# A change to a kernel

A Trainium2 kernel in Tile for eight cores. Each change is traced through the code before it is run; then its result is given, and at the end why.

## The reference

~~~python
import numpy as np
import jax
import jax.numpy as jnp
def _softmax(x, axis=-1):
    return jax.nn.softmax(x, axis=axis)
def _gelu(x):
    return jax.nn.gelu(x, approximate=True)
def _silu(x):
    return jax.nn.silu(x)
def _sigmoid(x):
    return jax.nn.sigmoid(x)
def _layernorm(x, axis=-1, eps=1e-05):
    m = jnp.mean(x, axis=axis, keepdims=True)
    v = jnp.var(x, axis=axis, keepdims=True)
    return (x - m) / jnp.sqrt(v + eps)
def _scatter_add(tgt, idx, src, axis=0):
    return tgt.at[idx].add(src)
def _segment_sum(src, seg, n):
    return jax.ops.segment_sum(src, seg, n)
kernel_name = 'mk_adaln_d1_jaxref_r8_cdbb3a'
def setup_float32(seed: int=0):
    np.random.seed(seed)
    _w = jnp.asarray
    def _L0_attn_setup():
        import jax, jax.numpy as jnp
        import numpy as np
        B, S, HID, QK, H = (2, 256, 256, 256, 16)
        DK, DV = (QK // H, HID // H)
        EPS = 1e-05
        key = jax.random.key(0)
        ks = jax.random.split(key, 8)
        sd = 1.0 / np.sqrt(HID)
        inp = {'x': jax.random.normal(ks[0], (B, S, HID), jnp.float32), 'wq': jax.random.normal(ks[1], (HID, QK), jnp.float32) * sd, 'bq': jnp.zeros((QK,), jnp.float32), 'wk': jax.random.normal(ks[2], (HID, QK), jnp.float32) * sd, 'bk': jnp.zeros((QK,), jnp.float32), 'wv': jax.random.normal(ks[3], (HID, HID), jnp.float32) * sd, 'bv': jnp.zeros((HID,), jnp.float32), 'wg': jax.random.normal(ks[4], (HID, HID), jnp.float32) * sd, 'bg': jnp.zeros((HID,), jnp.float32), 'wo': jax.random.normal(ks[5], (HID, HID), jnp.float32) * sd, 'bo': jnp.zeros((HID,), jnp.float32), 'gn_w': jnp.ones((HID,), jnp.float32), 'gn_b': jnp.zeros((HID,), jnp.float32), 'gamma': 1.0 - jnp.exp(jnp.linspace(-np.log(32.0), -np.log(512.0), H)).astype(jnp.float32)}
        return inp
    _L0_attn_in = _L0_attn_setup()
    def _L0_ffn_setup():
        import jax, jax.numpy as jnp
        import numpy as np
        NUM_EXPERTS = 8
        TOP_K = 2
        EMB = 256
        MLP = 512
        B, S = (4, 128)
        key = jax.random.key(0)
        ks = jax.random.split(key, 5)
        scale_x = 1.0
        return {'x': jax.random.normal(ks[0], (B, S, EMB), dtype=jnp.float32), 'gate_kernel': jax.random.normal(ks[1], (EMB, NUM_EXPERTS), dtype=jnp.float32) / np.sqrt(EMB), 'w0_kernel': jax.random.normal(ks[2], (NUM_EXPERTS, EMB, MLP), dtype=jnp.float32) / np.sqrt(EMB), 'w1_kernel': jax.random.normal(ks[3], (NUM_EXPERTS, EMB, MLP), dtype=jnp.float32) / np.sqrt(EMB), 'wo_kernel': jax.random.normal(ks[4], (NUM_EXPERTS, MLP, EMB), dtype=jnp.float32) / np.sqrt(MLP)}
    _L0_ffn_in = _L0_ffn_setup()
    _L0_c = _w((lambda *s: np.random.randn(*s).astype(np.float32) * 0.05)(4, 256))
    _L0_wmod = _w((lambda *s: np.random.randn(*s).astype(np.float32) * 0.05)(256, 6 * 256) * 256 ** (-0.5))
    _d = {'L0_attn_x': _L0_attn_in['x'], 'L0_attn_wq': _L0_attn_in['wq'], 'L0_attn_bq': _L0_attn_in['bq'], 'L0_attn_wk': _L0_attn_in['wk'], 'L0_attn_bk': _L0_attn_in['bk'], 'L0_attn_wv': _L0_attn_in['wv'], 'L0_attn_bv': _L0_attn_in['bv'], 'L0_attn_wg': _L0_attn_in['wg'], 'L0_attn_bg': _L0_attn_in['bg'], 'L0_attn_wo': _L0_attn_in['wo'], 'L0_attn_bo': _L0_attn_in['bo'], 'L0_attn_gn_w': _L0_attn_in['gn_w'], 'L0_attn_gn_b': _L0_attn_in['gn_b'], 'L0_attn_gamma': _L0_attn_in['gamma'], 'L0_ffn_gate_kernel': _L0_ffn_in['gate_kernel'], 'L0_ffn_w0_kernel': _L0_ffn_in['w0_kernel'], 'L0_ffn_w1_kernel': _L0_ffn_in['w1_kernel'], 'L0_ffn_wo_kernel': _L0_ffn_in['wo_kernel'], 'L0_c': _L0_c, 'L0_wmod': _L0_wmod}
    _x0 = _d['L0_attn_x']
    _d['L0_attn_x'] = jax.random.normal(jax.random.fold_in(jax.random.key(0), 1), (4, 512, 256), dtype=_x0.dtype)
    del _x0
    return _d
def reference_float32(L0_attn_x, L0_attn_wq, L0_attn_bq, L0_attn_wk, L0_attn_bk, L0_attn_wv, L0_attn_bv, L0_attn_wg, L0_attn_bg, L0_attn_wo, L0_attn_bo, L0_attn_gn_w, L0_attn_gn_b, L0_attn_gamma, L0_ffn_gate_kernel, L0_ffn_w0_kernel, L0_ffn_w1_kernel, L0_ffn_wo_kernel, L0_c, L0_wmod):
    def _L0_attn_ref(x, wq, bq, wk, bk, wv, bv, wg, bg, wo, bo, gn_w, gn_b, gamma):
        import jax, jax.numpy as jnp
        import numpy as np
        B, S, HID, QK, H = (2, 256, 256, 256, 16)
        DK, DV = (QK // H, HID // H)
        EPS = 1e-05
        b, s, hid = x.shape
        h = gamma.shape[0]
        dk = wq.shape[1] // h
        dv = hid // h
        q = (x @ wq + bq).reshape(b, s, h, dk).transpose(0, 2, 1, 3)
        k = (x @ wk + bk).reshape(b, s, h, dk).transpose(0, 2, 1, 3)
        v = (x @ wv + bv).reshape(b, s, h, dv).transpose(0, 2, 1, 3)
        idx = jnp.arange(s)
        diff = idx[:, None] - idx[None, :]
        expn = jnp.maximum(diff, 0).astype(x.dtype)
        dmask = jnp.where(diff >= 0, gamma[:, None, None] ** expn, 0.0)
        scores = jnp.einsum('bhnd,bhmd->bhnm', q, k) * dmask
        ret = jnp.einsum('bhnm,bhmv->bhnv', scores, v)
        mean = ret.mean(axis=(2, 3), keepdims=True)
        var = ((ret - mean) ** 2).mean(axis=(2, 3), keepdims=True)
        norm = (ret - mean) * jax.lax.rsqrt(var + EPS)
        norm = norm * gn_w.reshape(h, dv)[None, :, None, :] + gn_b.reshape(h, dv)[None, :, None, :]
        ro = norm.transpose(0, 2, 1, 3).reshape(b, s, hid)
        gate = jax.nn.silu(x @ wg + bg)
        out = gate * ro @ wo + bo
        return out
    def _L0_ffn_ref(x, gate_kernel, w0_kernel, w1_kernel, wo_kernel):
        import jax, jax.numpy as jnp
        import numpy as np
        NUM_EXPERTS = 8
        TOP_K = 2
        EMB = 256
        MLP = 512
        B, S = (4, 128)
        gate_logits = jnp.einsum('bsd,de->bse', x, gate_kernel)
        top_k_weights, top_k_indices = jax.lax.top_k(gate_logits, TOP_K)
        top_k_weights = jax.nn.softmax(top_k_weights.astype(jnp.float32), axis=-1).astype(x.dtype)
        one_hot = jax.nn.one_hot(top_k_indices, NUM_EXPERTS, dtype=x.dtype)
        combine = jnp.einsum('bsk,bske->bse', top_k_weights, one_hot)
        h0 = jnp.einsum('bsd,edm->bsem', x, w0_kernel)
        h1 = jnp.einsum('bsd,edm->bsem', x, w1_kernel)
        inter = jax.nn.silu(h0) * h1
        out = jnp.einsum('bse,bsem,emd->bsd', combine, inter, wo_kernel)
        return out
    x = L0_attn_x
    mod = (_silu(L0_c) @ L0_wmod).reshape(L0_c.shape[0], 6, 1, -1)
    sa, ca, ga, sb, cb, gb = (mod[:, 0], mod[:, 1], mod[:, 2], mod[:, 3], mod[:, 4], mod[:, 5])
    ga = (2 * (ga >= 0) - 1) * jnp.maximum(jnp.abs(ga), 0.25)
    gb = (2 * (gb >= 0) - 1) * jnp.maximum(jnp.abs(gb), 0.25)
    h = _layernorm(x, axis=-1) * (1 + ca) + sa
    x = x + ga * _L0_attn_ref(h, L0_attn_wq, L0_attn_bq, L0_attn_wk, L0_attn_bk, L0_attn_wv, L0_attn_bv, L0_attn_wg, L0_attn_bg, L0_attn_wo, L0_attn_bo, L0_attn_gn_w, L0_attn_gn_b, L0_attn_gamma)
    h = _layernorm(x, axis=-1) * (1 + cb) + sb
    x = x + gb * _L0_ffn_ref(h, L0_ffn_gate_kernel, L0_ffn_w0_kernel, L0_ffn_w1_kernel, L0_ffn_wo_kernel)
    return x
_drawn_inputs = setup_float32
def setup_float32(seed=0):
    import zlib
    import numpy as np
    out = dict(_drawn_inputs(seed))
    spreads = {'L0_attn_bq': (0.0, 0.45),
     'L0_attn_bk': (0.0, 0.39),
     'L0_attn_bv': (0.0, 0.381),
     'L0_attn_bg': (0.0, 0.438),
     'L0_attn_bo': (0.0, 0.286),
     'L0_attn_gn_w': (1.0, 0.2),
     'L0_attn_gn_b': (0.0, 0.416)}
    factors = {}
    for name, (base, spread) in spreads.items():
        noise = np.random.default_rng([zlib.crc32(name.encode()), seed]).standard_normal(out[name].shape)
        drawn = base * np.exp(spread * noise) if base else spread * noise
        out[name] = jnp.asarray(drawn.astype(out[name].dtype))
    for name, factor in factors.items():
        out[name] = (out[name] * factor).astype(out[name].dtype)
    return out
def setup_inputs():
    return {k: jnp.asarray(v).astype(jnp.bfloat16) for k, v in setup_float32(0).items()}
def reference(**inputs):
    out = reference_float32(**{k: v.astype(jnp.float32) for k, v in inputs.items()})
    return jax.tree.map(lambda v: v.astype(jnp.bfloat16), out)
~~~

## The kernel

This version passes the check below. Parts that the changes do not touch are left out, as marked.

~~~python
import concourse.bass as bass
import concourse.tile as tile
from concourse import mybir
from concourse.libnrt import (
    PhysicalAddress,
    get_dma_mask_from_physical,
    logical_to_physical_core_id,
)
F32 = mybir.dt.float32
BF = mybir.dt.bfloat16
I32 = mybir.dt.int32
U32 = mybir.dt.uint32
ALU = mybir.AluOpType
ACT = mybir.ActivationFunctionType
ENG = mybir.EngineType
EPS = 1e-5
C = 96
def input_shard_spec():
    b = ("core_a", "core_b")
    spec = {"L0_attn_x": (b, None, None), "L0_c": (b, None)}
    for n in ("wq", "wk", "wv", "wg"):
        spec["L0_attn_" + n] = (None, "hbm")
    for n in ("bq", "bk", "bv", "bg", "gn_w", "gn_b", "gamma"):
        spec["L0_attn_" + n] = ("hbm",)
    return spec
def kernel(tc, ins, outs):
    nc = tc.nc
    A = {k.replace("L0_", "").replace("attn_", "").replace("ffn_", "f_"): v[:] for k, v in ins.items()}
# ... lines 29 to 31 left out
    with (
        tc.sbuf_pool(name="cst", bufs=1) as cst,
        tc.sbuf_pool(name="wts", bufs=1) as wts,
        tc.sbuf_pool(name="act", bufs=1) as act,
        tc.sbuf_pool(name="rot", bufs=2) as rot,
    ):
        def wview(n):
            return A[n].rearrange("(k p) n -> p k n", p=128)
        g8 = cst.tile([8, 1], BF, name="g8")
        nc.gpsimd.dma_start(g8[:], A["gamma"].rearrange("(h o) -> h o", o=1), allow_slow_non_contiguous=True)
        GGr = act.tile([128, 2, 256], BF, name="GGr")
        abr = act.tile([128, 2], F32, name="abr")
        F = act.tile([128, 8, 512], BF, name="F")
        Fz = F[:].rearrange("p r n -> p (r n)").bitcast(U32)
        nc.vector.memset(Fz[:, 0:1024], 0)
        nc.gpsimd.memset(Fz[:, 1024:2048], 0)
        with tc.collective(replica_groups=[list(range(8))], shared_outs=[GGr[:], abr[:], F[:]], sems=6) as cc:
            with (
# ... lines 50 to 52 left out
            ):
                ps2cm = tc.psum_pool(name="ps2", bufs=1)
                ps2 = ps2cm.__enter__()
                cT = cst.tile([128, 2], BF, name="cT")
                nc.scalar.dma_start(cT[:], A["c"].rearrange("o (k p) -> p (o k)", p=128), allow_slow_non_contiguous=True)
                wmod = wts.tile([128, 2, 1536], BF, name="wmod")
                wmv = A["wmod"].rearrange("(k p) n -> p k n", p=128)
                nc.scalar.dma_start(wmod[:, :, 0:512], wmv[:, :, 0:512])
                xb = act.tile([128, 4, 256], BF, name="xb")
                xv = A["x"][0].rearrange("(t p) d -> p t d", p=128)
                for h in range(2):
                    nc.sync.dma_start(xb[:, 2 * h:2 * h + 2, :], xv[:, 2 * h:2 * h + 2, :])
                wqT = wts.tile([128, 2, 128], BF, name="wqT")
                wkv = wts.tile([128, 2, 256], BF, name="wkv")
                wgT = wts.tile([128, 2, 128], BF, name="wgT")
                nc.sync.dma_start(wkv[:, :, 0:128], wview("wk"))
                tz = cst.tile([8, 256], BF, name="tz")
                z8 = cst.tile([8, 128], F32, name="z8")
                td = nc.dram_tensor("tdecay", [8, 256], BF)
                D = cst.tile([128, 8, 128], BF, name="D")
                nc.vector.memset(tz[:], 0.0)
                nc.vector.memset(tz[:, 127:128], 1.0)
                nc.vector.memset(z8[:], 0.0)
                zr = cst.tile([128, 128], F32, name="zr")
                brow = cst.tile([128, 256], BF, name="brow")
                ones = cst.tile([128, 128], BF, name="ones")
                cols = cst.tile([128, 6], BF, name="cols")
                colf = cst.tile([128, 6], F32, name="colf")
                gsrc = A["gamma"]
                def colload(eng, i, n):
                    eng.dma_start(cols[:, i:i + 1], A[n].rearrange("(p o) -> p o", o=1), allow_slow_non_contiguous=True)
                ident = cst.tile([128, 128], BF, name="ident")
                flip = cst.tile([128, 128], BF, name="flip")
                mhalf = cst.tile([128, 2], F32, name="mhalf")
                epsr = cst.tile([128, 1], F32, name="epsr")
                bob = cst.tile([128, 256], BF, name="bob")
                nc.vector.memset(ones[:], 1.0)
                nc.vector.memset(flip[:], 1.0)
                nc.vector.memset(ident[:], 1.0)
                nc.vector.memset(mhalf[:], -0.5)
                nc.vector.memset(epsr[:], 0.0)
                nc.vector.memset(brow[:].bitcast(U32), 0)
                nc.vector.memset(bob[:].bitcast(U32), 0)
                nc.gpsimd.affine_select(out=flip[:], in_=flip[:], pattern=[[1, 128]], compare_op=ALU.is_equal,
                                        fill=0.0, base=-127, channel_multiplier=1)
                st = act.tile([128, 4, 6], F32, name="st")
                mv = act.tile([128, 4, 2], F32, name="mv")
                rs = act.tile([128, 4], F32, name="rs")
                xn = act.tile([128, 4, 256], BF, name="xn")
                def lnstat(t):
                    nc.vector.bn_stats(st[:, t, :], xb[:, t, :])
                    nc.vector.bn_aggr(mv[:, t, :], st[:, t, :])
                def lnrstd(h):
                    ts = slice(2 * h, 2 * h + 2)
                    nc.vector.tensor_scalar(rs[:, ts], mv[:, ts, 1], EPS, None, ALU.add)
                    nc.gpsimd.tensor_tensor(rs[:, ts], rs[:, ts], mhalf[:], ALU.pow)
                lnstat(0)
                lnstat(1)
                lnrstd(0)
                nc.gpsimd.affine_select(out=ident[:], in_=ident[:], pattern=[[1, 128]], compare_op=ALU.is_equal,
                                        fill=0.0, base=0, channel_multiplier=-1)
                nc.vector.tensor_tensor_scan(tz[:, 128:256], g8[:, 0:1].to_broadcast([8, 128]), z8[:], 1.0, ALU.mult, ALU.add)
                colload(nc.sync, 0, "bq")
                colload(nc.sync, 1, "bk")
                nc.sync.dma_start(cols[:, 2:3], bass.AP(gsrc.tensor, gsrc.offset, [[1, 8], [0, 16], [1, 1]]),
                                  allow_slow_non_contiguous=True)
                nc.sync.dma_start(td[:], tz[:])
                nc.sync.dma_start(wqT[:], wview("wq"))
                nc.sync.dma_start(wkv[:, :, 128:256], wview("wv"))
                nc.sync.dma_start(brow[0:1, 0:128], A["bk"].rearrange("(o n) -> o n", o=1))
                nc.sync.dma_start(brow[0:1, 128:256], A["bv"].rearrange("(o n) -> o n", o=1))
                tda = td[:]
                for g in range(2):
                    nc.sync.dma_start(D[:, 4 * g:4 * g + 4, :], bass.AP(tda.tensor, tda.offset + g * 1024, [[1, 128], [256, 4], [1, 128]]))
                nc.sync.dma_start(wgT[:], wview("wg"))
                nc.sync.dma_start(wmod[:, :, 512:1536], wmv[:, :, 512:1536])
                wo = wts.tile([128, 2, 256], BF, name="wo")
                nc.sync.dma_start(wo[:, 0, :], A["wo"][bass.ds(hh * 128, 128), :])
                nc.sync.dma_start(wo[:, 1, :], A["wo"][bass.ds(128 - hh * 128, 128), :])
                xo = act.tile([128, 2, 256], BF, name="xo")
                nc.sync.dma_start(xo[:], A["x"][0, bass.ds(hh * 256, 256), :].rearrange("(t p) d -> p t d", p=128))
                w0 = wts.tile([128, 8, 2, 512], BF, name="w0")
                w1 = wts.tile([128, 8, 2, 512], BF, name="w1")
                w2 = wts.tile([128, 8, 4, 256], BF, name="w2")
                gk = wts.tile([128, 2, 8], BF, name="gk")
                nc.sync.dma_start(bob[0:1, :], A["bo"].rearrange("(o n) -> o n", o=1))
                nc.sync.dma_start(gk[:], A["f_gate_kernel"].rearrange("(k p) n -> p k n", p=128))
                def wload(e):
                    nc.sync.dma_start(w0[:, e], A["f_w0_kernel"][e].rearrange("(k p) n -> p k n", p=128))
                    nc.sync.dma_start(w1[:, e], A["f_w1_kernel"][e].rearrange("(k p) n -> p k n", p=128))
                    nc.sync.dma_start(w2[:, e], A["f_wo_kernel"][e].rearrange("(k p) n -> p k n", p=128))
                for e in range(2):
                    wload(e)
                ipar = cst.tile([128, 2], I32, name="ipar")
                nc.gpsimd.iota(ipar[:], pattern=[[0, 2]], base=0, channel_multiplier=1)
                vb = act.tile([128, 4, 8 * 128 + 128], BF, name="vb")
                GG = act.tile([128, 2, 2, 256], BF, name="GG")
                ob = act.tile([128, 512], BF, name="ob")
                x1 = act.tile([128, 2, 256], F32, name="x1")
                sc = cst.tile([128, 2], BF, name="sc")
                nc.scalar.activation(sc[:], cT[:], ACT.Silu)
                for h in (1, 0):
                    nc.scalar.activation(vb[:, 2 * h:2 * h + 2, :].rearrange("p c n -> p (c n)").bitcast(F32), epsr[:, 0:1].to_broadcast([128, 1152]), ACT.Copy)
                nc.gpsimd.memset(zr[:], 0.0)
                lnstat(2)
                mpar = cst.tile([128, 2], F32, name="mpar")
                bd = cst.tile([128, 128], BF, name="bd")
                bda = cst.tile([128, 128], F32, name="bda")
                tri = cst.tile([128, 128], BF, name="tri")
                itc = cst.tile([128, C], BF, name="itc")
                it8 = cst.tile([128, 8], U32, name="it8")
                scb = cst.tile([128, 2, 128], BF, name="scb")
                modc = cst.tile([128, 8], F32, name="modc")
                def sel(t, v):
                    nc.gpsimd.memset(t[:], v)
                    tv = t[:].rearrange("p (a b) -> p a b", b=16)
                    nc.gpsimd.affine_select(out=tv, in_=tv, pattern=[[-16, 8], [0, 16]], compare_op=ALU.is_ge,
                                            fill=0.0, base=0, channel_multiplier=1)
                    nc.gpsimd.affine_select(out=tv, in_=tv, pattern=[[16, 8], [0, 16]], compare_op=ALU.is_ge,
                                            fill=0.0, base=15, channel_multiplier=-1)
                def vdiag(c):
                    return vb[:, c, 0:8 * 144].rearrange("p (h x) -> p h x", x=144)[:, :, 0:16]
                dk8 = D[:, :, 127]
                Dq = cst.tile([128, 128], F32, name="Dq")
                g128 = Dq[:, 127:128]
                bqe = cst.tile([128, 2], F32, name="bqe")
                hT = act.tile([128, 2, 512], BF, name="hT")
                qeo = act.tile([128, 2, 512], BF, name="qeo")
                qd = act.tile([128, 512], BF, name="qd")
                kT = act.tile([128, 512], BF, name="kT")
                kd = act.tile([128, 3, 128], BF, name="kd")
                sb_ = act.tile([128, 3, 128], BF, name="sb_")
                st2 = act.tile([128, 4, 6], F32, name="st2")
                gab = act.tile([128, 512], F32, name="gab")
                gsg = act.tile([128, 512], F32, name="gsg")
                wos = wts.tile([128, 2, 256], BF, name="wos")
                bog = act.tile([128, 256], BF, name="bog")
                pr = ps1.tile([128, 512], F32, name="pr")
                am = [rot.tile([128, 8, 128], BF, name="am%d" % c, tag="am") for c in range(4)]
                s3 = [rot.tile([128, 512], BF, name="s3%d" % c, tag="s3") for c in range(4)]
                hs_ = [slice(0, 256), slice(256, 512)]
                def warm(n):
                    for i in range(n):
                        nc.tensor.matmul(pr[:, 0:256].rearrange("p (a n) -> p a n", a=2), ones[:],
                                         ones[:].unsqueeze(1).to_broadcast([128, 2, 128]), start=True, stop=True)
                def modcols(j0, offs):
                    pm = pp.tile([128, 4], F32, name="pm%d" % j0, tag="pp")
                    for j, off in enumerate(offs):
                        for k in range(2):
                            nc.tensor.matmul(pm[:, j:j + 1], wmod[:, k, off:off + 128], sc[:, k:k + 1],
                                             start=(k == 0), stop=(k == 1))
                    return pm
                def modcols_evac(j0, pm):
                    nc.vector.tensor_copy(modc[:, j0:j0 + 2], pm[:, 0:2])
                    nc.vector.tensor_scalar_add(modc[:, j0 + 2:j0 + 4], pm[:, 2:4], 1.0)
                def norm(h):
                    for u in (2 * h, 2 * h + 1):
                        nc.vector.tensor_scalar(xn[:, u, :], xb[:, u, :], mv[:, u, 0:1], rs[:, u:u + 1], ALU.subtract, ALU.mult)
                def transp(h):
                    pt = [pp.tile([128, 256], F32, name="pt%d%d" % (h, k), tag="pp") for k in range(2)]
                    for k in range(2):
                        for t in range(2):
                            nc.tensor.matmul(pt[k][:, t * 128:(t + 1) * 128], xn[:, 2 * h + t, k * 128:(k + 1) * 128], flip[:], start=True, stop=True)
                    nc.scalar.activation(hT[:, 0, hs_[h]], pt[0][:], ACT.Identity, bias=modc[:, 0:1], scale=modc[:, 2:3])
                    nc.vector.tensor_scalar(hT[:, 1, hs_[h]], pt[1][:], modc[:, 3:4], modc[:, 1:2], ALU.mult, ALU.add)
                def rev(a):
                    return bass.AP(a.tensor, a.offset + 127, [list(a.ap[0]), [128, 2], [-1, 128]])
                def projk(h):
                    pk = pp.tile([128, 256], F32, name="pk%d" % h, tag="pp")
                    for k in range(2):
                        nc.tensor.matmul(pk[:], wkv[:, k, 0:128], hT[:, k, hs_[h]], start=(k == 0), stop=(k == 1))
                    nc.vector.tensor_scalar(kT[:, hs_[h]], pk[:], colf[:, 1:2], None, ALU.add)
                def projq(h):
                    pq = pp.tile([128, 256], F32, name="pq%d" % h, tag="pp")
                    for k in range(2):
                        nc.tensor.matmul(pq[:].rearrange("p (c n) -> p c n", c=2), wqT[:, k, :], rev(hT[:, k, hs_[h]]), start=(k == 0), stop=(k == 1))
                    for par in range(2):
                        nc.scalar.activation(qeo[:, par, hs_[h]], pq[:], ACT.Identity, bias=bqe[:, par:par + 1], scale=mpar[:, par:par + 1])
                    return pq
                def qdec(h, pq):
                    n0 = 1 - h
                    nc.vector.scalar_tensor_tensor(qd[:, h * 256 + n0 * 128:h * 256 + 256].rearrange("p (c n) -> p c n", n=128),
                                                   pq[:, n0 * 128:256].rearrange("p (c n) -> p c n", n=128),
                                                   colf[:, 0:1], Dq[:].unsqueeze(1).to_broadcast([128, 2 - n0, 128]), ALU.add, ALU.mult)
                def projkv(c):
                    pkv = pp.tile([128, 256], F32, name="pkv%d" % c, tag="pp")
                    o = 0 if c < 3 else 128
                    for k in range(2):
                        nc.tensor.matmul(pkv[:, o:256], hT[:, k, c * 128:(c + 1) * 128], wkv[:, k, o:256], start=(k == 0), stop=False)
                    nc.tensor.matmul(pkv[:, o:256], ones[:], brow[:, o:256], start=False, stop=True)
                    nc.scalar.activation(vdiag(c), pkv[:, 128:256].rearrange("p (h x) -> p h x", x=16), ACT.Copy)
                    if c < 3:
                        nc.vector.tensor_tensor(kd[:, c, :].rearrange("p (h x) -> p h x", x=16), pkv[:, 0:128].rearrange("p (h x) -> p h x", x=16),
                                                dk8.unsqueeze(2).to_broadcast([128, 8, 16]), ALU.mult)
                def projg(h):
                    pg = pp.tile([128, 256], F32, name="pg%d" % h, tag="pp")
                    for k in range(2):
                        nc.tensor.matmul(pg[:].rearrange("p (c n) -> p c n", c=2), wgT[:, k, :], rev(hT[:, k, hs_[h]]), start=(k == 0), stop=(k == 1))
                    nc.scalar.activation(GG[:, h, 1, :], pg[:], ACT.Silu, bias=colf[:, 3:4])
                def state(c):
                    pu = pp.tile([128, 128], F32, name="pu%d" % c, tag="pp")
                    nc.tensor.matmul(pu[:], kd[:, c, :], vdiag(c), start=True, stop=True)
                    if c == 0:
                        nc.vector.tensor_tensor(sb_[:, 0, :], pu[:], bd[:], ALU.mult)
                    else:
                        um = rot.tile([128, 128], F32, name="um")
                        nc.vector.tensor_tensor(um[:], pu[:], bd[:], ALU.mult)
                        nc.vector.scalar_tensor_tensor(sb_[:, c, :], sb_[:, c - 1, :], g128, um[:], ALU.mult, ALU.add)
                def scores(c):
                    cs = slice(c * 128, (c + 1) * 128)
                    pA = ps2.tile([128, 2, 512], F32, name="psA%d" % c, tag="sA")
                    pB = ps2.tile([128, 2, 512], F32, name="psB%d" % c, tag="sB")
                    for i in range(4):
                        r = slice(32 * i, 32 * i + 32)
                        nc.tensor.matmul((pA, pB)[i // 2][:, i % 2, 0:256].rearrange("p (a n) -> p a n", a=2), kT[r, cs], qeo[r, :, cs], start=True, stop=True,
                                         tile_position=(32 * i, 0))
                    return pA, pB
                def maskA(c, pA):
                    nc.vector.tensor_tensor(am[c][:, 0:4, :].rearrange("p (i a) n -> p i (a n)", a=2), pA[:, :, 0:256],
                                            D[:, 0:4, :].rearrange("p (i a) n -> p i (a n)", a=2), ALU.mult)
                def maskB(c, pB, h0=4):
                    b = (h0 - 4) // 2
                    nc.scalar.activation(s3[c][:, b * 256:].rearrange("p (i m) -> p i m", i=2 - b), pB[:, b:2, 0:256], ACT.Copy)
                    nc.gpsimd.tensor_tensor(am[c][:, h0:8, :].rearrange("p a n -> p (a n)"), s3[c][:, b * 256:], D[:, h0:8, :].rearrange("p a n -> p (a n)"), ALU.mult)
                def retn(c):
                    cs = slice(c * 128, (c + 1) * 128)
                    if c:
                        nc.tensor.matmul(pr[:, cs], sb_[:, c - 1, :], qd[:, cs], start=True, stop=False)
                    for h in range(8):
                        nc.tensor.matmul(pr[:, cs], vb[:, c, h * 128:(h + 1) * 128], am[c][:, h, :], start=(c == 0 and h == 0), stop=(h == 7))
                    nc.vector.bn_stats(st2[:, c, :], pr[:, cs])
                def sqmean(a, b):
                    s3v = st2[:, a:b, :].rearrange("p c (h s) -> p (c h) s", s=3)
                    nc.vector.scalar_tensor_tensor(s3v[:, :, 0], s3v[:, :, 1], 64.0, s3v[:, :, 1], ALU.mult, ALU.mult)
                    if a == 0:
                        nc.vector.tensor_scalar(st2[:, 0, 0:1], st2[:, 0, 0:1], 512.0 * EPS, None, ALU.add)
                def gprod(a, b):
                    h = a // 2
                    g = slice(a % 2 * 128, a % 2 * 128 + (b - a) * 128)
                    nc.vector.tensor_tensor(GG[:, h, 0, g], pr[:, a * 128:b * 128], GG[:, h, 1, g], ALU.mult)
                def modrow(g):
                    gs = slice(g * 256, g * 256 + 256)
                    off = (512, 1280)[g]
                    pgm = pp.tile([128, 256], F32, name="pgm%d" % g, tag="pp")
                    for k in range(2):
                        nc.tensor.matmul(pgm[:], scb[:, k, :], wmod[:, k, off:off + 256], start=(k == 0), stop=(k == 1))
                    nc.scalar.activation(gab[:, gs], pgm[:], ACT.Abs, scale=2.0)
                    nc.scalar.activation(gsg[:, gs], pgm[:], ACT.Copy)
                def modrow_sign(g, part=None):
                    gs = slice(g * 256, g * 256 + 256)
                    if part != 1:
                        nc.vector.tensor_scalar(gsg[:, gs], gsg[:, gs], 0.0, 0.5, ALU.is_ge, ALU.subtract)
                    if part != 0:
                        nc.vector.scalar_tensor_tensor(gab[:, gs], gab[:, gs], 0.5, gsg[:, gs], ALU.max, ALU.mult)
                warm(12)
                norm(0)
                modcols_evac(0, modcols(0, (0, 128, 256, 384)))
                warm(4)
                lnstat(3)
                lnrstd(1)
                colload(nc.gpsimd, 3, "bg")
                colload(nc.gpsimd, 4, "gn_w")
                colload(nc.gpsimd, 5, "gn_b")
                sel(bd, 1.0)
                transp(0)
                nc.vector.tensor_scalar(ipar[:], ipar[:], 4, 1, ALU.logical_shift_right, ALU.bitwise_and)
                nc.vector.tensor_copy(mpar[:, 1:2], ipar[:, 0:1])
                nc.vector.tensor_scalar(mpar[:, 0:1], mpar[:, 1:2], -1.0, 1.0, ALU.mult, ALU.add)
                nc.vector.tensor_copy(colf[:, 0:3], cols[:, 0:3])
                nc.vector.tensor_scalar(bqe[:], mpar[:], colf[:, 0:1], None, ALU.mult)
                warm(3)
                projk(0)
                pq0 = projq(0)
                norm(1)
                transp(1)
                nc.vector.tensor_tensor_scan(Dq[:], colf[:, 2:3].to_broadcast([128, 128]), zr[:], 1.0, ALU.mult, ALU.add)
                qdec(0, pq0)
                warm(3)
# ... lines 331 to 345 left out
                retn(0)
                nc.vector.tensor_copy(scb[:], sc[:].unsqueeze(2).to_broadcast([128, 2, 128]))
                projkv(2)
                state(1)
                nc.vector.tensor_copy(colf[:, 3:6], cols[:, 3:6])
                nc.scalar.activation(bda[:], bd[:], ACT.Copy, scale=1.0 / 8192.0)
                p3 = scores(3)
                maskB(3, p3[1], 6)
# ... lines 354 to 359 left out
                projg(0)
                nc.gpsimd.iota(it8[:], pattern=[[1, 8]], base=0, channel_multiplier=0, allow_small_or_imprecise_dtypes=True)
                nc.gpsimd.iota(itc[:], pattern=[[1, C]], base=1, channel_multiplier=0, allow_small_or_imprecise_dtypes=True)
                nc.gpsimd.memset(tri[:], 1.0)
                nc.gpsimd.affine_select(out=tri[:], in_=tri[:], pattern=[[1, 128]], compare_op=ALU.is_ge,
                                        fill=0.0, base=0, channel_multiplier=-1)
                nc.gpsimd.memset(bog[:].bitcast(U32), 0)
                retn(2)
                projg(1)
                modrow(0)
                gprod(0, 2)
                ps2cm.__exit__(None, None, None)
                ps3cm = tc.psum_pool(name="ps3", bufs=1)
                ps3 = ps3cm.__enter__()
                pas = [ps3.tile([128, 256], F32, name="pa%d" % t)[:] for t in range(2)]
                pxt = [ps3.tile([128, 256], F32, name="pxt%d" % k)[:] for k in range(2)]
# ... lines 376 to 381 left out
                pst = pp.tile([128, 24], F32, name="pst", tag="pp")
# ... lines 383 to 391 left out
                ab = act.tile([128, 4], F32, name="ab")
                gm = act.tile([128, 3], F32, name="gm")
                def pair(dst, src, sem):
                    for arm in tc.SwitchCoreId([ENG.Pool]):
                        peer = arm.logical ^ 1
                        pp_ = logical_to_physical_core_id(peer, arm.node_id_4)
                        pa = PhysicalAddress.from_phys(pp_, node_id=arm.node_id_4)
                        mask = get_dma_mask_from_physical(arm.pa.phys, pp_)
                        cc.remote_dma(dst, src(peer % 2), remote_sem=sem, pid=pa.pnc, routing_id=pa.rid, dma_engine_mask=mask)
                        if sem is cc.sems[1]:
                            for sm, d in ((cc.sems[0], GGr), (sem, abr)):
                                cc.wait_inc(sm, bin(mask).count("1"), acquire=[d[:]])
                pair(GGr[:], lambda q: GG[:, q, :, :], cc.sems[0])
                nc.vector.tensor_reduce(gm[:], pst[:].rearrange("p (c s) -> p s c", s=3), mybir.AxisListType.X, ALU.add)
                nc.vector.scalar_tensor_tensor(ab[:, 3:4], gm[:, 1:2], -4096.0, gm[:, 1:2], ALU.mult, ALU.mult)
                nc.vector.scalar_tensor_tensor(ab[:, 2:3], gm[:, 0:1], gm[:, 2:3], ab[:, 3:4], ALU.add, ALU.add)
                nc.gpsimd.tensor_tensor(ab[:, 2:3], ab[:, 2:3], mhalf[:, 0:1], ALU.pow)
                gks = wts.tile([128, 2, 8], BF, name="gks")
                sbb = wts.tile([128, 2, 128], BF, name="sbb")
                rc = act.tile([128, 2, 8], F32, name="rc")
                nc.vector.tensor_scalar(ab[:, 3:4], gm[:, 1:2], -64.0, None, ALU.mult)
                modrow_sign(0, 1)
                nc.vector.tensor_tensor(gks[:], gk[:], modc[:, 6:8].unsqueeze(2).to_broadcast([128, 2, 8]), ALU.mult)
                nc.vector.tensor_tensor(ab[:, 0:1], ab[:, 2:3], colf[:, 4:5], ALU.mult)
                nc.vector.scalar_tensor_tensor(ab[:, 1:2], ab[:, 3:4], ab[:, 0:1], colf[:, 5:6], ALU.mult, ALU.add)
                pair(abr[:], lambda q: ab[:, 0:2], cc.sems[1])
                for j in range(2):
                    nc.gpsimd.tensor_tensor(wos[:, j, :], wo[:, j, :], gab[:, 0:256], ALU.mult)
                nc.vector.tensor_copy(sbb[:], modc[:, 4:6].unsqueeze(2).to_broadcast([128, 2, 128]))
                nc.vector.tensor_tensor(bog[0:1, :], bob[0:1, :], gab[0:1, 0:256], ALU.mult)
                prc = pp.tile([128, 2, 8], F32, name="prc", tag="pp")
                for k in range(2):
# ... lines 424 to 427 left out
                Gn = act.tile([128, 2, 256], BF, name="Gn")
                gb_ = act.tile([128, 2, 256], BF, name="gb")
                GGf = GG[:].rearrange("p h j n -> p (h j n)")
                def gnorm(i, raw, gate, v):
                    nc.vector.tensor_scalar(gb_[:, i, :], gate, v[:, 1:2], None, ALU.mult)
                    nc.vector.scalar_tensor_tensor(Gn[:, i, :], raw, v[:, 0:1], gb_[:, i, :], ALU.mult, ALU.add)
                gnorm(0, GGf[:, bass.ds(hh * 512, 256)], GGf[:, bass.ds(hh * 512 + 256, 256)], ab)
                for t in range(2):
                    nc.tensor.matmul(pas[t], ones[:], bog[:], start=False, stop=False)
                for k in range(2):
                    nc.tensor.matmul(pxt[k].rearrange("p (a n) -> p a n", a=2), bog[:, kbs[k]],
                                     ones[:].unsqueeze(1).to_broadcast([128, 2, 128]), start=False, stop=False)
                nc.vector.tensor_copy(rc[:], prc[:])
                nc.gpsimd.memset(w0[0:1, 2:8, 0, 0:1], 0.0)
                for e in range(2, 8):
                    wload(e)
                pl = pp.tile([128, 2, 8], F32, name="pl", tag="pp")
                st3 = act.tile([128, 2, 6], F32, name="st3")
                mv3 = act.tile([128, 2, 2], F32, name="mv3")
                rs3 = act.tile([128, 2], F32, name="rs3")
                nmr = act.tile([128, 2], F32, name="nmr")
                xn2 = act.tile([128, 2, 256], BF, name="xn2")
                x1T = act.tile([128, 2, 256], BF, name="x1T")
                lg = act.tile([128, 2, 8], F32, name="lg")
                mc = act.tile([128, 2, 8], F32, name="mc")
# ... lines 453 to 457 left out
                for t in range(2):
                    nc.tensor.matmul(pas[t], Gn[:, 1, kbs[t]], wos[:, 1, :], start=False, stop=True)
                    nc.vector.bn_stats(st3[:, t, :], pas[t])
                for k in range(2):
                    nc.tensor.matmul(pxt[k], wos[:, 1, kbs[k]], Gn[:, 1, :], start=False, stop=True)
# ... lines 463 to 465 left out
                for t in range(2):
                    nc.vector.bn_aggr(mv3[:, t, :], st3[:, t, :])
                nc.vector.tensor_scalar(rs3[:], mv3[:, :, 1], EPS, None, ALU.add)
                nc.gpsimd.tensor_tensor(rs3[:], rs3[:], mhalf[:], ALU.pow)
                nc.vector.tensor_tensor(mc[:], rc[:, 0:1, :].to_broadcast([128, 2, 8]), mv3[:, :, 0:1].to_broadcast([128, 2, 8]), ALU.mult)
                warm(2)
                modrow_sign(1, 0)
# ... lines 473 to 475 left out
                nc.vector.tensor_tensor(lg[:], pl[:], mc[:], ALU.subtract)
                nc.vector.tensor_tensor(lg[:], lg[:], rs3[:].unsqueeze(2).to_broadcast([128, 2, 8]), ALU.mult)
                nc.vector.tensor_tensor(lg[:], lg[:], rc[:, 1:2, :].to_broadcast([128, 2, 8]), ALU.add)
                nc.gpsimd.tensor_tensor(nmr[:], mv3[:, :, 0], rs3[:], ALU.mult)
                nc.gpsimd.tensor_scalar(nmr[:], nmr[:], -1.0, None, ALU.mult)
                for t in range(2):
                    nc.scalar.activation(xn2[:, t, :], pas[t], ACT.Identity, bias=nmr[:, t:t + 1], scale=rs3[:, t:t + 1])
                warm(9)
                m8 = act.tile([128, 2, 8], F32, name="m8")
                i8 = act.tile([128, 2, 8], U32, name="i8")
# ... lines 486 to 489 left out
                eq = act.tile([128, 2, 2, 8], BF, name="eq")
                nc.vector.tensor_tensor(eq[:], it8[:].unsqueeze(1).unsqueeze(1).to_broadcast([128, 2, 2, 8]),
                                        i8[:, :, 0:2].unsqueeze(3).to_broadcast([128, 2, 2, 8]), ALU.is_equal)
                psr = pp.tile([128, 2, 8], F32, name="psr", tag="pp")
# ... lines 494 to 498 left out
                sel = act.tile([128, 2, 8], BF, name="sel")
                nc.vector.tensor_tensor(sel[:], eq[:, :, 0, :], eq[:, :, 1, :], ALU.add)
                warm(6)
                cnt = act.tile([128, 1], I32, name="cnt")
                xgm = act.tile([128, 1], F32, name="xgm")
                dm = act.tile([128, 2], F32, name="dm")
                nc.vector.tensor_tensor(dm[:], m8[:, :, 0], m8[:, :, 1], ALU.subtract)
                th = act.tile([128, 2], F32, name="th")
                nc.scalar.activation(th[:], dm[:], ACT.Tanh, scale=0.5)
                slot = act.tile([128, 2, 8], BF, name="slot")
# ... lines 509 to 515 left out
            ):
                h2T = act.tile([128, 2, 256], BF, name="h2T")
                P = act.tile([128, 2, 8, C], BF, name="P")
                Pw = act.tile([128, 2, 8, C], BF, name="Pw")
                comb = act.tile([128, 2, 8], F32, name="comb")
                w12 = act.tile([128, 2, 2], F32, name="w12")
                eqw = act.tile([128, 2, 2, 8], F32, name="eqw")
                def pbuild(a, b):
                    for t in range(2):
                        nc.vector.tensor_tensor(P[:, t, a:b, :], itc[:].unsqueeze(1).to_broadcast([128, b - a, C]),
                                                slot[:, t, a:b].unsqueeze(2).to_broadcast([128, b - a, C]), ALU.is_equal)
                def weights():
                    nc.vector.tensor_scalar(w12[:, :, 0], th[:], 0.5, 0.5, ALU.mult, ALU.add)
                    nc.vector.tensor_scalar(w12[:, :, 1], th[:], -0.5, 0.5, ALU.mult, ALU.add)
                    nc.vector.tensor_tensor(eqw[:].rearrange("p t j e -> p (t j) e"), eq[:].rearrange("p t j e -> p (t j) e"),
                                            w12[:].rearrange("p t j -> p (t j)").unsqueeze(2).to_broadcast([128, 4, 8]), ALU.mult)
                    nc.vector.tensor_tensor(comb[:], eqw[:, :, 0, :], eqw[:, :, 1, :], ALU.add)
                def pwbuild(a, b):
                    for t in range(2):
                        nc.gpsimd.tensor_tensor(Pw[:, t, a:b, :], P[:, t, a:b, :],
                                                comb[:, t, a:b].unsqueeze(2).to_broadcast([128, b - a, C]), ALU.mult)
                xgT = act.tile([128, 2, 8, C], BF, name="xgT")
                PT = act.tile([C, 8, 256], BF, name="PT")
                po = [pq.tile([128, 256], F32, name="po%d" % t, tag="o") for t in range(2)]
                ysb = act.tile([C, 8, 256], BF, name="ysb")
                inters = {}
                ys = {}
                def gath(a, b):
                    es = slice(a, b)
                    for k, tag in ((0, "a"), (1, "b")):
                        pg_ = pq.tile([128, b - a, C], F32, name="pg%d%d" % (a, k), tag=tag)
                        for t in range(2):
                            nc.tensor.matmul(pg_[:], xn2[:, t, k * 128:(k + 1) * 128], P[:, t, es, :], start=(t == 0), stop=(t == 1))
                        for u, w in (((0, 1), (1, b - a)) if a == 0 else ((0, b - a),)):
                            if k == 0:
                                nc.scalar.activation(xgT[:, k, a + u:a + w, :], pg_[:, u:w, :], ACT.Identity, bias=modc[:, 4 + k:5 + k], scale=modc[:, 6 + k:7 + k])
                            else:
                                nc.vector.tensor_scalar(xgT[:, k, a + u:a + w, :], pg_[:, u:w, :], modc[:, 6 + k:7 + k], modc[:, 4 + k:5 + k], ALU.mult, ALU.add)
                def ptr(g):
                    ptt = pq.tile([C, 4, 256], BF, name="ptt%d" % g, tag="y")
                    for j in range(4):
                        for t in range(2):
                            nc.tensor.transpose(ptt[:, j, t * 128:(t + 1) * 128], Pw[:, t, 4 * g + j, :], ident[:])
                    nc.scalar.activation(PT[:, 4 * g:4 * g + 4, :], ptt[:], ACT.Copy)
                def ffn(e):
                    p0 = pq.tile([128, 4, C], F32, name="p0%d" % e, tag="a")
                    p1 = pq.tile([128, 4, C], F32, name="p1%d" % e, tag="b")
                    for w, p in ((w0, p0), (w1, p1)):
                        for m in range(4):
                            for k in range(2):
                                nc.tensor.matmul(p[:, m, :], w[:, e, k, m * 128:(m + 1) * 128], xgT[:, k, e, :], start=(k == 0), stop=(k == 1))
                    s0 = rot.tile([128, 4, C], BF, name="s0%d" % e, tag="s0")
                    nc.scalar.activation(s0[:], p0[:], ACT.Silu)
                    inters[e] = rot.tile([128, 4, C], BF, name="in%d" % e, tag="inter")
                    nc.vector.tensor_tensor(inters[e][:], p1[:], s0[:], ALU.mult)
                def yout(e):
                    py = pq.tile([C, 256], F32, name="py%d" % e, tag="y")
                    for m in range(4):
                        nc.tensor.matmul(py[:], inters[e][:, m, :], w2[:, e, m, :], start=(m == 0), stop=(m == 3))
                    ys[e] = ysb[:, e, :]
                    nc.vector.tensor_tensor(ys[e], py[:], gab[0:C, 256:512], ALU.mult)
                def cmb(e):
                    for t in range(2):
                        nc.tensor.matmul(po[t][:], PT[:, e, t * 128:(t + 1) * 128], ys[e], start=(e == 0), stop=(e == 7))
                def overflow():
                    with tc.If(nv > C, preferred_fallthrough_block=False):
                        cov = act.tile([128, 2, 8], F32, name="cov")
                        nc.vector.tensor_scalar(cov[:], slot[:], float(C) + 0.5, None, ALU.is_ge)
                        nc.vector.tensor_tensor(cov[:], cov[:], comb[:], ALU.mult)
                        for t in range(2):
                            pt2 = pq.tile([128, 2, 128], BF, name="pt2%d" % t, tag="y")
# ... lines 587 to 590 left out
                        with tc.For_i(0, 8) as e:
                            inter = rot.tile([128, 4, 256], BF, name="fint", tag="fint")
                            for m in range(4):
                                p0 = pq.tile([128, 256], F32, name="fp0%d" % m, tag="a")
                                p1 = pq.tile([128, 256], F32, name="fp1%d" % m, tag="b")
# ... lines 596 to 599 left out
                                s0 = rot.tile([128, 256], BF, name="fs0%d" % m, tag="fs0")
                                nc.scalar.activation(s0[:], p0[:], ACT.Silu)
                                nc.vector.tensor_tensor(inter[:, m, :], p1[:], s0[:], ALU.mult)
                            for t in range(2):
                                py = pq.tile([128, 256], F32, name="fpy%d" % t, tag="y")
# ... lines 605 to 607 left out
                                yg = rot.tile([128, 256], F32, name="fyg%d" % t, tag="fyg")
# ... lines 609 to 649 left out
                def m_of(r):
                    return get_dma_mask_from_physical(logical_to_physical_core_id(root + r, arm.node_id_4),
                                                      logical_to_physical_core_id(root, arm.node_id_4))
# ... lines 653 to 666 left out
~~~

## The check

Each version is built for the chip and then run in the instruction-level simulator with its race detector on. The run must end, and the outputs must be finite and agree with the reference within bounds. A version can fail by a data race, a semaphore race, a deadlock, NaN or inf, wrong values, a read of memory that it has not written, or a refusal by the build. The simulator fills memory that was never written with NaN and refuses most reads of bytes that still belong to an earlier tile. Tile gives a tile its slot at its first write; tiles of one tag take their slots in the order in which the code first writes them, while other ready work may be reordered; a deadlock over slots is found when the kernel is built. The race detector takes semaphore waits and drains, with what follows from them, as order. Queue order serves between TensorE's matmuls and transposes, except in the row-tile case below; on another engine it does not order a compute instruction's write after an earlier compute instruction's read, whatever the distance. It also counts as data races, when nothing orders them, two engines on one PSUM bank and 32-partition quadrant, reads included; two matmuls from different row tiles of one tiling mode into one bank and quadrant; and two Pool instructions in which different Q7 cores both read or both write the same 16 partitions, the cores being counted from each operand's start partition. A wait on an engine's compute instruction covers its earlier compute instructions. Most reads of SBUF or PSUM bytes last written under another tensor's name are refused, padding included.

## Change 1, to the kernel above

~~~diff
--- before.py
+++ after.py
@@ -39,6 +39,8 @@
             return A[n].rearrange("(k p) n -> p k n", p=128)
         g8 = cst.tile([8, 1], BF, name="g8")
         nc.gpsimd.dma_start(g8[:], A["gamma"].rearrange("(h o) -> h o", o=1), allow_slow_non_contiguous=True)
+        ipar = cst.tile([128, 2], I32, name="ipar")
+        nc.gpsimd.iota(ipar[:], pattern=[[0, 2]], base=0, channel_multiplier=1)
         GGr = act.tile([128, 2, 256], BF, name="GGr")
         abr = act.tile([128, 2], F32, name="abr")
         F = act.tile([128, 8, 512], BF, name="F")
@@ -91,33 +93,37 @@
                 nc.vector.memset(ident[:], 1.0)
                 nc.vector.memset(mhalf[:], -0.5)
                 nc.vector.memset(epsr[:], 0.0)
-                nc.vector.memset(brow[:].bitcast(U32), 0)
-                nc.vector.memset(bob[:].bitcast(U32), 0)
+                mpar = cst.tile([128, 2], F32, name="mpar")
+                nc.vector.tensor_scalar(ipar[:], ipar[:], 4, 1, ALU.logical_shift_right, ALU.bitwise_and)
+                nc.vector.tensor_copy(mpar[:, 1:2], ipar[:, 0:1])
+                nc.vector.tensor_scalar(mpar[:, 0:1], mpar[:, 1:2], -1.0, 1.0, ALU.mult, ALU.add)
                 nc.gpsimd.affine_select(out=flip[:], in_=flip[:], pattern=[[1, 128]], compare_op=ALU.is_equal,
                                         fill=0.0, base=-127, channel_multiplier=1)
                 st = act.tile([128, 4, 6], F32, name="st")
                 mv = act.tile([128, 4, 2], F32, name="mv")
                 rs = act.tile([128, 4], F32, name="rs")
                 xn = act.tile([128, 4, 256], BF, name="xn")
-                def lnstat(t):
-                    nc.vector.bn_stats(st[:, t, :], xb[:, t, :])
-                    nc.vector.bn_aggr(mv[:, t, :], st[:, t, :])
+                def lnstat(*ts):
+                    for t in ts:
+                        nc.vector.bn_stats(st[:, t, :], xb[:, t, :])
+                    for t in ts:
+                        nc.vector.bn_aggr(mv[:, t, :], st[:, t, :])
                 def lnrstd(h):
                     ts = slice(2 * h, 2 * h + 2)
                     nc.vector.tensor_scalar(rs[:, ts], mv[:, ts, 1], EPS, None, ALU.add)
                     nc.gpsimd.tensor_tensor(rs[:, ts], rs[:, ts], mhalf[:], ALU.pow)
-                lnstat(0)
-                lnstat(1)
+                lnstat(0, 1)
                 lnrstd(0)
                 nc.gpsimd.affine_select(out=ident[:], in_=ident[:], pattern=[[1, 128]], compare_op=ALU.is_equal,
                                         fill=0.0, base=0, channel_multiplier=-1)
                 nc.vector.tensor_tensor_scan(tz[:, 128:256], g8[:, 0:1].to_broadcast([8, 128]), z8[:], 1.0, ALU.mult, ALU.add)
                 colload(nc.sync, 0, "bq")
                 colload(nc.sync, 1, "bk")
+                nc.sync.dma_start(wqT[:], wview("wq"))
+                nc.vector.memset(brow[:].bitcast(U32), 0)
+                nc.sync.dma_start(td[:], tz[:])
                 nc.sync.dma_start(cols[:, 2:3], bass.AP(gsrc.tensor, gsrc.offset, [[1, 8], [0, 16], [1, 1]]),
                                   allow_slow_non_contiguous=True)
-                nc.sync.dma_start(td[:], tz[:])
-                nc.sync.dma_start(wqT[:], wview("wq"))
                 nc.sync.dma_start(wkv[:, :, 128:256], wview("wv"))
                 nc.sync.dma_start(brow[0:1, 0:128], A["bk"].rearrange("(o n) -> o n", o=1))
                 nc.sync.dma_start(brow[0:1, 128:256], A["bv"].rearrange("(o n) -> o n", o=1))
@@ -125,10 +131,13 @@
                 for g in range(2):
                     nc.sync.dma_start(D[:, 4 * g:4 * g + 4, :], bass.AP(tda.tensor, tda.offset + g * 1024, [[1, 128], [256, 4], [1, 128]]))
                 nc.sync.dma_start(wgT[:], wview("wg"))
+                colload(nc.sync, 3, "bg")
                 nc.sync.dma_start(wmod[:, :, 512:1536], wmv[:, :, 512:1536])
                 wo = wts.tile([128, 2, 256], BF, name="wo")
                 nc.sync.dma_start(wo[:, 0, :], A["wo"][bass.ds(hh * 128, 128), :])
                 nc.sync.dma_start(wo[:, 1, :], A["wo"][bass.ds(128 - hh * 128, 128), :])
+                colload(nc.sync, 4, "gn_w")
+                colload(nc.sync, 5, "gn_b")
                 xo = act.tile([128, 2, 256], BF, name="xo")
                 nc.sync.dma_start(xo[:], A["x"][0, bass.ds(hh * 256, 256), :].rearrange("(t p) d -> p t d", p=128))
                 w0 = wts.tile([128, 8, 2, 512], BF, name="w0")
@@ -143,8 +152,6 @@
                     nc.sync.dma_start(w2[:, e], A["f_wo_kernel"][e].rearrange("(k p) n -> p k n", p=128))
                 for e in range(2):
                     wload(e)
-                ipar = cst.tile([128, 2], I32, name="ipar")
-                nc.gpsimd.iota(ipar[:], pattern=[[0, 2]], base=0, channel_multiplier=1)
                 vb = act.tile([128, 4, 8 * 128 + 128], BF, name="vb")
                 GG = act.tile([128, 2, 2, 256], BF, name="GG")
                 ob = act.tile([128, 512], BF, name="ob")
@@ -153,9 +160,8 @@
                 nc.scalar.activation(sc[:], cT[:], ACT.Silu)
                 for h in (1, 0):
                     nc.scalar.activation(vb[:, 2 * h:2 * h + 2, :].rearrange("p c n -> p (c n)").bitcast(F32), epsr[:, 0:1].to_broadcast([128, 1152]), ACT.Copy)
-                nc.gpsimd.memset(zr[:], 0.0)
+                nc.vector.memset(bob[:].bitcast(U32), 0)
                 lnstat(2)
-                mpar = cst.tile([128, 2], F32, name="mpar")
                 bd = cst.tile([128, 128], BF, name="bd")
                 bda = cst.tile([128, 128], F32, name="bda")
                 tri = cst.tile([128, 128], BF, name="tri")
@@ -306,23 +312,19 @@
                         nc.vector.scalar_tensor_tensor(gab[:, gs], gab[:, gs], 0.5, gsg[:, gs], ALU.max, ALU.mult)
                 warm(12)
                 norm(0)
+                nc.vector.tensor_tensor(bqe[:], mpar[:], cols[:, 0:1].to_broadcast([128, 2]), ALU.mult)
+                nc.vector.tensor_copy(colf[:, 0:2], cols[:, 0:2])
+                sel(bd, 1.0)
+                nc.gpsimd.memset(zr[:], 0.0)
                 modcols_evac(0, modcols(0, (0, 128, 256, 384)))
                 warm(4)
+                transp(0)
                 lnstat(3)
                 lnrstd(1)
-                colload(nc.gpsimd, 3, "bg")
-                colload(nc.gpsimd, 4, "gn_w")
-                colload(nc.gpsimd, 5, "gn_b")
-                sel(bd, 1.0)
-                transp(0)
-                nc.vector.tensor_scalar(ipar[:], ipar[:], 4, 1, ALU.logical_shift_right, ALU.bitwise_and)
-                nc.vector.tensor_copy(mpar[:, 1:2], ipar[:, 0:1])
-                nc.vector.tensor_scalar(mpar[:, 0:1], mpar[:, 1:2], -1.0, 1.0, ALU.mult, ALU.add)
-                nc.vector.tensor_copy(colf[:, 0:3], cols[:, 0:3])
-                nc.vector.tensor_scalar(bqe[:], mpar[:], colf[:, 0:1], None, ALU.mult)
                 warm(3)
                 projk(0)
                 pq0 = projq(0)
+                nc.vector.tensor_copy(colf[:, 2:3], cols[:, 2:3])
                 norm(1)
                 transp(1)
                 nc.vector.tensor_tensor_scan(Dq[:], colf[:, 2:3].to_broadcast([128, 128]), zr[:], 1.0, ALU.mult, ALU.add)
~~~

### Trace

1. Hunks in order.
 - a: `ipar` tile (cst, [128,2] I32, 8 bytes per partition) and its Pool `iota` move up, before the collective opens.
 - b: the memsets of `brow` and `bob` leave the early Vector block. `mpar` and the three Vector instructions on `ipar`/`mpar` come in there. `lnstat` takes several t. `wqT`, `td` and `cols[:, 2:3]` DMAs are reordered, and the `brow` memset is placed between `wqT` and `td`.
 - c: `colload` of 3, 4, 5 joins the sync queue.
 - d: the old `ipar` lines go.
 - e: the Pool memset of `zr` goes, and a Vector memset of `bob` stands there. The old `mpar` tile line goes.
 - f: `bqe` is made from `cols` directly, `colf[:, 0:2]` is copied, `sel(bd)` moves up, the `zr` memset moves down to stand just after it, `transp(0)` moves before `lnstat(3)`, and `colf[:, 2:3]` is copied after `projq(0)`.

2. Hunk a and the `mpar` lines. `iota` writes p into both columns of `ipar`. Then `tensor_scalar(ipar, ipar, 4, 1, logical_shift_right, bitwise_and)` gives (p>>4)&1: p=0 gives 0, p=16 gives 1, p=127 gives 7&1=1. `mpar[:, 1:2]` takes that and `mpar[:, 0:1]` is 1 minus it. These are the same instructions as before, only earlier. Pool writes and Vector reads under the tile name `ipar`, so the generated semaphore orders them. Both columns of `mpar` are written before `bqe` or `projq` reads them.

3. `lnstat(0, 1)`: two `bn_stats` into `st[:, 0]`, `st[:, 1]`, then two `bn_aggr` into `mv[:, 0]`, `mv[:, 1]`. Slices differ per t, so interleaving changes no value. `lnstat(2)` and `lnstat(3)` have a one-element tuple and run as before. `lnrstd(1)` reads `mv[:, 2:4, 1]`, both written by then, and `norm(1)` follows it. Closed.

4. `brow`: could its memset wipe the loaded biases? Code order is `memset(brow)`, then `dma_start(td)`, `cols`, `wv`, and only then `dma_start(brow[0:1, 0:128])` and `brow[0:1, 128:256]`. The memset comes first, both DMA writes wait for it as write-after-write, and row 0 ends with bk and bv. Rows 1 to 127 are zero for the `ones` matmul in `projkv`. Closed by those two lines standing below the memset.

5. `td`: the scan into `tz[:, 128:256]` precedes `dma_start(td[:], tz[:])`, and the `D` loads come after it in the code. All 256 columns of `tz` are written (memset, 1.0 at column 127, scan). The relative order of producer and consumer is unchanged.

6. `cols` and `colf`: columns 0, 1 and 2 are loaded on sync before Vector reads them; 3, 4, 5 are loaded on sync before `tensor_copy(colf[:, 3:6], cols[:, 3:6])`. Each column has one DMA under the name `cols`. `colf[:, 0:2]` is copied before `projk(0)` reads column 1 and before `qdec(0)` reads column 0. `colf[:, 2:3]` is copied before the scan making `Dq`. `projg` reads column 3 after the late copy. Nothing is read unwritten.

7. Is the new `bqe` operand legal? `tensor_tensor(bqe, mpar, cols[:, 0:1].to_broadcast([128, 2]), mult)`: [128,2] F32 times a BF16 broadcast, both in SBUF and starting at partition 0, hence the same quadrant. The product is exact: mpar is 0 or 1, so bqe is bq or 0, as before.

8. `sel(bd)` and `zr` on Pool: every operand starts at partition 0, so each Q7 core keeps its own 16 partitions. `zr` is written before the scan into `Dq` reads it. The name `sel` is rebound to a tile only much later, after this call. Tag "pp" still sees pm0, pt00, pt01, pk0, pq0 in that order, so no new slot cycle arises.

9. `bob`: could its memset now land after its load? The load is `nc.sync.dma_start(bob[0:1, :], A["bo"]...)`, standing just before the `gk` load and before `def wload`. The memset `nc.vector.memset(bob[:].bitcast(U32), 0)` stands after `wload(e)` for e in 0, 1 and after the two `vb` activations, where the `zr` memset used to be. So code order is DMA first, memset second.

10. Following step 9. The memset covers [128, 128] U32, that is all 512 bytes of each of 128 partitions, row 0 included. Dependencies are tracked in the order the code writes, so the memset is held behind the DMA as a write-after-write. There is no race and no unwritten read: row 0 holds bo, then is set to zero on every schedule. No printed line loads `bob` again.

11. The reader: `tensor_tensor(bog[0:1, :], bob[0:1, :], gab[0:1, 0:256], mult)`. It now gives 0 times ga = 0, and `bog` is all zeros, its other rows cleared by the Pool memset. The matmuls `pas[t] += ones.T @ bog` and the `pxt[k]` pair then add zero. The output bias bo is dropped from x1 and from its transpose.

12. Size of the loss. `setup_float32` draws bo as 0.286 times standard normal, not zero. |ga| is at least 0.25 by the reference. The missing term ga*bo has a spread of about 0.25*0.286 = 0.07 per column, repeated for every token, with peaks near 0.2 over 256 columns. x is of order 1, so the residual output shifts by several percent of its scale, well above bfloat16 rounding near 1 (under 0.01). The second layernorm, the gate logits and the top-2 choice also see the shifted x1, so some tokens change experts. All values remain finite.

13. Weighing. Moved reads in steps 2 to 8 have their writers in front of them. The one fault is the `bob` memset placed below its own load; it occurs on every schedule and gives finite results lacking bo. Some lines are left out, but no printed line restores row 0. The forecast is wrong values, the remaining doubt being the unprinted bounds.

Verdict before the run: it gives wrong values (chance of passing: 4 in 100).

### Result

The version gave wrong values.

~~~text
AssertionError: relative error 7.182319e-02 > 2e-2
assert 0.07182319491169616 < 0.02
~~~

## Trying a fix

Steps 9 to 11 found it: the late `bob` memset drops the output bias, and the relative error 7.182319e-02 against 2e-2 fits step 12's estimate of 0.07. The repair places the memset ahead of the load; directly before it keeps the early Vector block short.

~~~diff
--- before.py
+++ after.py
@@ -145,4 +145,5 @@
                 w2 = wts.tile([128, 8, 4, 256], BF, name="w2")
                 gk = wts.tile([128, 2, 8], BF, name="gk")
+                nc.vector.memset(bob[:].bitcast(U32), 0)
                 nc.sync.dma_start(bob[0:1, :], A["bo"].rearrange("(o n) -> o n", o=1))
                 nc.sync.dma_start(gk[:], A["f_gate_kernel"].rearrange("(k p) n -> p k n", p=128))
@@ -161,5 +162,4 @@
                 for h in (1, 0):
                     nc.scalar.activation(vb[:, 2 * h:2 * h + 2, :].rearrange("p c n -> p (c n)").bitcast(F32), epsr[:, 0:1].to_broadcast([128, 1152]), ACT.Copy)
-                nc.vector.memset(bob[:].bitcast(U32), 0)
                 lnstat(2)
                 bd = cst.tile([128, 128], BF, name="bd")
~~~

The load of `bo` now waits for the memset, so row 0 holds the bias when `bog` is formed. The memset keeps its place among the Vector instructions, after that of `brow` and before `lnstat(2)`, and no tile or slot is added. The sync queue gains one wait on Vector, which itself waits for nothing later on that queue. What remains is a second fault hidden by the first, perhaps in a line left out; the trace's other moves look sound. Chance of passing: 93 in 100.

The patched version passed the check.

The run confirms that with the `bob` memset above its load the version passes; the patched version was not run on a chip. The patch cures the fault and keeps the early Vector block as short as the change made it. What it gives up is some freedom: the `bo` load, and the sync loads queued behind it, now wait for that memset. The code would also allow it beside the `brow` memset.

## Why change 1 failed

Tile orders writes to the same bytes of a tile as the code writes them. That keeps the writes free of a race, and here it faithfully keeps the wrong order. Before the change the `bob` memset stood in the early Vector block, above the load, which protected row 0.

A chip would be harmed too, since the program itself orders the erasure; not run there.

The trace in hindsight. The forecast was right. Step 9 decided it by setting the `bob` memset against its load in code order; steps 10 and 11 carried it to a zero `bog`. These steps hold.

Step 12's estimate takes |ga| as 0.25, and the drawn `L0_c` and `L0_wmod` are so small that the reference's floor of 0.25 sets it. The estimate lies close to the reported error, but that error is relative and is taken after the later layers, so the two are not the same measure.

The result settles step 13's doubt about the unprinted bounds: the limit is 2e-2. The patched version keeps the moves that steps 2 to 8 judged, and its pass bears out their conclusions.

To carry over. When a clearing memset of a tile is moved, find every write, by a DMA or an engine, whose data in that tile is still to be read below the memset's new place, and check that the memset stands above that write in the code or leaves its bytes alone; Tile will faithfully order a late memset after the write, and the data is erased without any race.
